# A change to a kernel

A Trainium2 kernel in raw Bass. Each change is traced through the code before it is run; then its result is given, and at the end why.

## The inputs

From the reference program:

~~~python
kernel_name = 'mk_conv_attn_hybrid_d2_conv_nchw128_r4_257eec'
~~~

The reference program's inputs, by name, type and shape:

~~~text
x: float32 [8, 32, 16, 16]
L0_conv_lin1_w: float32 [32, 32]
L0_conv_lin1_b: float32 [32]
L0_conv_dw_w: float32 [32, 1, 3, 3]
L0_conv_dw_b: float32 [32]
L0_conv_fc_in_w: float32 [32, 32]
L0_conv_mam_in_w: float32 [2, 32, 65]
L0_conv_mam_conv_w: float32 [2, 48, 4]
L0_conv_mam_conv_b: float32 [2, 48]
L0_conv_mam_dt_bias: float32 [2, 1]
L0_conv_mam_A_log: float32 [2, 1]
L0_conv_mam_D: float32 [2, 1]
L0_conv_mam_norm_w: float32 [2, 16]
L0_conv_mam_out_w: float32 [2, 16, 32]
L0_conv_fc_out_w: float32 [32, 32]
L0_conv_bn_g: float32 [32]
L0_conv_bn_b: float32 [32]
L0_conv_conv4_w: float32 [32, 32]
L0_conv_conv4_b: float32 [32]
L1_attn_W_Q: float32 [32, 32]
L1_attn_W_K: float32 [32, 32]
L1_attn_W_V: float32 [32, 32]
L1_ffn_router_w: float32 [32, 8]
L1_ffn_router_b: float32 [8]
L1_ffn_expert_w: float32 [8, 32, 32]
L1_ffn_expert_b: float32 [8, 32]
~~~

## The kernel

This version passes the check below. Parts that the changes do not touch are left out, as marked.

~~~python
from contextlib import ExitStack
import concourse.bass as bass
from concourse import mybir
F32 = mybir.dt.float32
BF16 = mybir.dt.bfloat16
ALU = mybir.AluOpType
ACT = mybir.ActivationFunctionType
AX_X = mybir.AxisListType.X
P = 128
B, C, H, W = 8, 32, 16, 16
L = H * W
BQ = P // C
BH = B // BQ
Q = 128
NC = L // Q
NBLK = BH * NC
N = BH * L
DIRS = 2
DI = 16
TAPS1 = 4
# ... lines 21 to 32 stand in the diff
           ("bn_avg", 128), ("bn_g", 1), ("bn_b", 1), ("conv4", 128), ("conv4_b", 1),
           ("centre", 128), ("mean32", 128), ("wq_t", 128), ("wk_t", 128), ("wv", 128),
           ("causal", 384)],
    "pd": [("router", 32), ("router_b", 128), ("experts", 256), ("experts_b", 128), ("rank", 128)],
}
def columns(pack):
    at, out = 0, {}
    for name, width in PACKS[pack]:
# ... lines 41 to 47 stand in the diff
            return ctx.enter_context(nc.sbuf_tensor(name, shape, dt))
        def sem(name):
            return ctx.enter_context(nc.semaphore(name))
        packs = {}
# ... lines 52 to 66 stand in the diff
        fold_w = sb("fold_w", [P, TAPS1, BQ, C])
        dt_w = sb("dt_w", [P, DIRS, BQ])
        pre = sb("pre", [P, 4, BH, L])
        tap3 = sb("tap3", [P, PAD, BH, L])
        s1 = sb("s1", [P, DIRS, BH, L])
        s2 = sb("s2", [P, DIRS, BH, L])
        cbd = sb("cbd", [P, DIRS, NBLK, BQ, Q])
        dt_raw = sb("dt_raw", [P, 32])
        dt_neg = sb("dt_neg", [P, 32])
        dt_exp = sb("dt_exp", [P, 32])
        dt_log = sb("dt_log", [P, 32])
        dt = sb("dt", [P, 32])
        dt_dir = sb("dt_dir", [P, DIRS, NBLK * BQ])
        neg_a = sb("neg_a", [P, 32])
        a_tok = sb("a_tok", [P, 32])
        da = sb("da", [P, 32])
        pfx = sb("pfx", [P, DIRS, BH, BQ, C])
        data1 = sb("data1", [P, DIRS, BQ * Q])
        lmat = sb("lmat", [P, 8, BQ * Q])
# ... lines 86 to 119 left out
        nmax = sb("nmax", [P, B, 2])
        prob = mmat[:, :, :, :].rearrange("p g q t -> p (g q t)")[:, 0:B * 384].rearrange("p (b t) -> p b t", b=B)
        probt = cbd[:, :, :, :, :].rearrange("p d k q t -> p (d k q t)")[:, 0:B * 384].rearrange("p (b t) -> p b t", b=B)
        den = sb("den", [P, B, NC])
        rden = sb("rden", [P, B, NC])
# ... lines 125 to 132 left out
        rank1 = sb("rank1", [P, BH, NC * BQ, E])
        best1 = sb("best1", [P, BH, NC * BQ])
        pick1 = sb("pick1", [P, BH, NC * BQ, E])
        rest = sb("rest", [P, BH, NC * BQ, E])
        top2 = sb("top2", [P, BH, NC * BQ])
        diff = sb("diff", [P, BH, NC * BQ])
        is2 = sb("is2", [P, BH, NC * BQ, E])
        rank2 = sb("rank2", [P, BH, NC * BQ, E])
        best2 = sb("best2", [P, BH, NC * BQ])
        pick2 = sb("pick2", [P, BH, NC * BQ, E])
        p2 = sb("p2", [P, BH, NC * BQ])
        psum2 = sb("psum2", [P, BH, NC * BQ])
        w1 = sb("w1", [P, BH, NC * BQ])
        w2 = sb("w2", [P, BH, NC * BQ])
        wsec = sb("wsec", [P, BH, NC * BQ, E])
        wfirst = sb("wfirst", [P, BH, NC * BQ, E])
        wtok = sb("wtok", [P, BH, NC * BQ, E])
        wtt = sb("wtt", [NC * BQ * E, BH, P])
        mix = lmat[:, :, :].rearrange("p g c -> p (g c)").rearrange("p (k e q c) -> p k e q c", k=NBLK, q=BQ, e=E)
# ... lines 152 to 159 stand in the diff
            "s1t_done dtbx_ready wbx_ready h_done h_copied y_done yd_ready yg_ready ysq_ready yms_done "
            "yln_ready yrs_ready yn_ready fold_done out_w_ready mq_ready o_done o_copied bn_stats_done "
            "bn_step bn_avg_done bn_var_ready bn_log bn_rs bn_scale_ready bn_shift_ready conv4_w_ready "
            "shift_done bias_ready conv4_done halved gate_ready x1_ready cen_done cen_ready csq_ready "
            "var_done l1_ready l1r_ready h1_ready q_done q_ready v_done v_copied bf_ready s_done nmax_ready "
            "prob_ready pt_done pt_copied o_att_done rden_ready normed_prob t2_ready cen2_done cen2_ready "
            "c2sq_ready var2_done l2_ready l2r_ready h2_ready router_done top1_ready is1_ready rank1_ready "
            "best1_ready pick1_ready rest_ready top2_ready diff_ready is2_ready rank2_ready best2_ready "
            "p2_ready psum2_ready w1_ready w2_ready wfirst_ready pick2_ready wsec_ready w_ready wt_done "
            "wt_copied e_done mix_ready summed last_summed mixed fin_ready".split())
        S = {n: sem(n) for n in names}
        block = ctx.enter_context(nc.Block())
        def blk_of(d, bh, step):
            return NC * bh + (step if d == 0 else NC - 1 - step)
        groups = [(d, bh, step) for d in range(DIRS) for bh in range(BH) for step in range(NC)]
        DT, CUM, HC, PB = 0, 32, 64, 192
        small = bank[7]
        dt_ps = small[:, DT:DT + 32]
        cum_ps = small[:, CUM:CUM + 32].rearrange("p (d g) -> p d g", d=DIRS)
        h_ps = small[:, HC:HC + DIRS * BH * C].rearrange("p (d b c) -> p d b c", d=DIRS, b=BH)
        pb_ps = small[:, PB:PB + BH * Q].rearrange("p (b q) -> p b q", b=BH)
        proj_bank = [bank[2], bank[3], bank[4], bank[5]]
        t_bank = bank[6]
        unit_bank = [bank[5], bank[4]]
# ... lines 184 to 194 stand in the diff
            return ap.rearrange("p (k q) -> p k q", q=Q)
        def half(ap, bh):
            return ap[:, L * bh:L * bh + L]
        def back(ap):
            n = ap.shape[-1]
            return ap[:, n - 1::-1] if len(ap.shape) == 2 else ap[:, :, n - 1::-1]
        def spread(ap, shape):
            names = "p a b"[:2 * len(ap.shape) - 1]
            parts = names.split()
# ... lines 204 to 224 stand in the diff
                    .then_inc(S["data1_ready"], 1)
            for q in range(BQ):
                pool.tensor_scalar(data1[:, 1, Q * q:Q * q + Q], packs["rev"], 1.0, None, ALU.mult)\
                    .then_inc(S["data1_ready"], 1)
            for s in range(1, TAPS1):
                pool.wait_ge(S["centred"], 3)
                pool.wait_ge(S["tap3_ready"], s)
                if s > 1:
                    pool.wait_ge(S["tapped3"], s - 1)
                pool.tensor_tensor(pre[:, 3, :, 0:L - s], tap3[:, s - 1, :, s:L], pre[:, 3, :, 0:L - s], ALU.add)\
                    .then_inc(S["tapped3"], 1)
            pool.wait_ge(S["pc_in"], 16)
            pool.tensor_scalar(idb[:, :], packs["ident"], 1.0, None, ALU.mult).then_inc(S["bf_ready"], 1)
            pool.tensor_scalar(caus[:, :], packs["causal"], 1.0, None, ALU.mult).then_inc(S["bf_ready"], 1)
            pool.wait_ge(S["x_in"], 16)
            pool.tensor_scalar(b_half[:, :], packs["conv4_b"], 0.5, None, ALU.mult).then_inc(S["halved"], 1)
            pool.tensor_scalar(x_half[:, :], x4[:, :], 0.5, None, ALU.mult).then_inc(S["halved"], 1)
            for k in range(NC):
                pool.wait_ge(S["mix_ready"], BQ)
                pool.tensor_tensor(mix[:, k, 0:E // 2, :, :], mix[:, k, 0:E // 2, :, :], mix[:, k, E // 2:E, :, :], ALU.add)\
                    .then_inc(S["summed"], 1)
# ... lines 246 to 265 stand in the diff
            act.activation(neg_a[:, :], packs["a_log"], ACT.Exp).then_inc(S["neg_a_ready"], 1)
            def centre_tap(n):
                act.wait_ge(S["proj_done"], PROJ_ORDER.index(n) + 1)
                act.activation(pre[:, n, :, :], proj_bank[n][:, :].rearrange("p (b l) -> p b l", b=BH), ACT.Copy,
                               scale=packs["tap_col"][:, TAPS1 * n + PAD:TAPS1 * n + TAPS1])\
                   .then_inc(S["centred"], 1)
            def other_taps(n):
                for s in range(1, TAPS1):
                    col = TAPS1 * n + PAD - s
                    act.activation(tap3[:, s - 1, :, :], proj_bank[n][:, :].rearrange("p (b l) -> p b l", b=BH),
                                   ACT.Copy, scale=packs["tap_col"][:, col:col + 1]).then_inc(S["tap3_ready"], 1)
            act.wait_ge(S["dt_step"], 2)
            act.activation(dt_exp[:, :], dt_neg[:, :], ACT.Exp).then_inc(S["dt_exp_done"], 1)
            act.wait_ge(S["dt_exp_done"], 1)
            act.activation(dt_log[:, :], dt_exp[:, :], ACT.Ln, bias=1.0).then_inc(S["dt_log_done"], 1)
            act.wait_ge(S["a_ready"], 1)
            act.activation(da[:, :], a_tok[:, :], ACT.Exp).then_inc(S["da_ready"], 1)
            centre_tap(0)
            centre_tap(2)
            act.wait_ge(S["cum_done"], 2)
            for d in range(DIRS):
                for bh in range(BH):
                    k = blk_of(d, bh, 1)
                    act.activation(pfx[:, d, bh, :, :], spread(cum_ps[:, d, BQ * k:BQ * k + BQ], [P, BQ, C]),
                                   ACT.Exp).then_inc(S["pfx_ready"], 1)
            act.preload_act_table(ACT.Silu)
            def silu(n):
                d, g = n // 2, n % 2
                if n == FOLDED:
                    act.wait_ge(S["proj_done"], PROJ_ORDER.index(n) + 1)
                    src = proj_bank[n][:, :].rearrange("p (b l) -> p b l", b=BH)
                else:
                    if n == 3:
                        act.wait_ge(S["tapped3"], PAD)
                    else:
                        act.wait_ge(S["tapped"], PAD * (n // 2 + 1))
                    src = pre[:, n, :, :]
                act.activation((s1, s2)[g][:, d, :, :], src, ACT.Silu, bias=packs["conv_b"][:, n:n + 1])\
# ... lines 304 to 310 stand in the diff
                                       ACT.Copy).then_inc(S["cbd_act"], 1)
            def state_copy(d, bh):
                act.wait_ge(S["h_done"], BH * d + bh + 1)
                act.activation(hst[:, d, bh, :], h_ps[:, d, bh, :], ACT.Copy).then_inc(S["h_copied"], 1)
            silu(0)
            silu(1)
            centre_tap(3)
            other_taps(3)
            silu(2)
            state_copy(0, 0)
            state_copy(0, 1)
            silu(3)
            act.preload_act_table_set("natural_log_exp_and_others")
            def square(u):
                d, bh = u // BH, u % BH
                act.wait_ge(S["yg_ready"], u + 1)
                act.activation(ysq[:, d, bh, :], yg[:, d, bh, :], ACT.Square).then_inc(S["ysq_ready"], 1)
            def rms(u):
                d, bh = u // BH, u % BH
                act.wait_ge(S["yms_done"], u + 1)
                act.activation(yln[:, d, bh, :], half(unit_bank[u % 2], 1), ACT.Ln, bias=eps[:, :]).then_inc(S["yln_ready"], 1)
                act.wait_ge(S["yln_ready"], u + 1)
                act.activation(yrs[:, d, bh, :], yln[:, d, bh, :], ACT.Exp, scale=-0.5).then_inc(S["yrs_ready"], 1)
            act.wait_ge(S["eps_ready"], 1)
# ... lines 335 to 344 left out
            for bh in range(BH):
                act.wait_ge(S["bn_stats_done"], bh + 1)
                act.activation(osb[:, bh, :], bank[bh][:, 0:L], ACT.Copy).then_inc(S["o_copied"], 1)
            act.wait_ge(S["bn_var_ready"], 1)
            act.activation(bn_v[:, 1:2], bn_v[:, 0:1], ACT.Ln, scale=-1.0, bias=eps[:, :]).then_inc(S["bn_log"], 1)
# ... lines 350 to 353 left out
            for bh in range(BH):
                act.wait_ge(S["conv4_done"], bh + 1)
                act.activation(gate[:, bh, :], bank[2 + bh][:, 0:L], ACT.Tanh, bias=bn_v[:, 5:6], scale=0.5)\
# ... lines 357 to 361 left out
            for bh in range(BH):
                act.wait_ge(S["var_done"], bh + 1)
                act.activation(l1[:, bh, :], bank[6 + bh][:, 0:L], ACT.Ln, bias=eps[:, :]).then_inc(S["l1_ready"], 1)
                act.wait_ge(S["l1_ready"], bh + 1)
                act.activation(l1r[:, bh, :], l1[:, bh, :], ACT.Exp, scale=-0.5).then_inc(S["l1r_ready"], 1)
            def probabilities(b):
                act.wait_ge(S["nmax_ready"], 2 * b + 2)
                sc = bank[3 + b % 3]
                act.activation(prob[:, b, 0:Q], sc[:, 0:Q], ACT.Exp, bias=nmax[:, b, 0:1],
                               accum_out=den[:, b, 0:1]).then_inc(S["prob_ready"], 1)
                act.activation(prob[:, b, Q:3 * Q], sc[:, Q:3 * Q], ACT.Exp, bias=nmax[:, b, 1:2],
                               accum_out=den[:, b, 1:2])\
                   .then_inc(S["prob_ready"], 1)
            def turned(b):
                act.wait_ge(S["pt_done"], b + 1)
                act.activation(probt[:, b, :], bank[6 + b % 2][:, 0:384], ACT.Copy).then_inc(S["pt_copied"], 1)
# ... lines 378 to 380 left out
            def ln2_root(bh):
                act.wait_ge(S["var2_done"], bh + 1)
                act.activation(l2[:, bh, :], bank[1 + bh][:, 0:L], ACT.Ln, bias=eps[:, :]).then_inc(S["l2_ready"], 1)
# ... lines 384 to 388 left out
            def w_copy(bh):
                act.wait_ge(S["wt_done"], bh + 1)
                act.activation(wtt[:, bh, :], wt_bank[bh][0:NC * BQ * E, 0:Q], ACT.Copy)\
                   .then_inc(S["wt_copied"], 1)
            def store_copy(k):
                act.wait_ge(S["mixed"], k + 1)
                act.activation(fin[:, k * Q:(k + 1) * Q], bank[k % 2 * 7][:, 0:Q], ACT.Copy)\
# ... lines 396 to 398 left out
            for b in range(2, B):
                probabilities(b)
                turned(b - 2)
            ln2_square(0)
            turned(6)
            turned(7)
            ln2_root(0)
            ln2_square(1)
            ln2_root(1)
            second_exp(0)
            w_copy(0)
            second_exp(1)
            store_copy(0)
            store_copy(1)
            w_copy(1)
            store_copy(2)
            store_copy(3)
        @block.tensor
        def _(pe):
            def keep_warm(n, scratch=7):
                for _ in range(n):
# ... lines 420 to 441 stand in the diff
                          packs["fc_out"][0:C, :], start=True, stop=True)
            pe.matmul(bank[6][:, 2 * P:3 * P], packs["wq_t"][0:C, :], packs["wk_t"][0:C, :],
                      start=True, stop=True).then_inc(S["fold_done"], 1)
            keep_warm(5, 7)
            pe.wait_ge(S["dt_w_ready"], 1)
            for bh in range(BH):
                pe.wait_ge(S["silu_done"], bh + 1)
                for c in range(NC):
                    k = NC * bh + c
                    mm = pe.matmul(dt_ps[:, 8 * k:8 * k + 8], o4[:, bh, PAD + Q * c:PAD + Q * c + Q],
                                   dt_w[:, :, :], start=True, stop=True)
            mm.then_inc(S["dt_done"], 1)
            def project(n):
                pe.wait_ge(S["proj_w_ready"], 1)
                pe.wait_ge(S["wc_copied"], 1)
                pe.matmul(proj_bank[n][:, :], proj_w[:, n, :, :], o4[:, :, PAD:PAD + L],
                          start=True, stop=True).then_inc(S["proj_done"], 1)
            def project_folded():
                pe.wait_ge(S["fold_w_ready"], 1)
                for k in range(TAPS1):
                    at = k if FOLDED < 2 else 2 * PAD - k
                    mm = pe.matmul(proj_bank[FOLDED][:, :], fold_w[:, k, :, :], o4[:, :, at:at + L],
                                   start=(k == 0), stop=(k == TAPS1 - 1))
                mm.then_inc(S["proj_done"], 1)
            def decay_sums():
                pe.wait_ge(S["a_ready"], 1)
                for d in range(DIRS):
                    pe.matmul(cum_ps[:, d, :], packs["tri"][:, P * d:P * d + P],
                              a_tok[:, :].rearrange("p (k d q) -> p d k q", d=DIRS, q=BQ)[:, d, :, :],
                              start=True, stop=True).then_inc(S["cum_done"], 1)
            def transposed(d):
                pe.wait_ge(S["s1_ready"], d + 1)
                if d == 0:
                    pe.wait_ge(S["out_w_ready"], DIRS)
                    pe.wait_ge(S["mq_ready"], 1)
                else:
                    pe.wait_ge(S["dtbx_ready"], 1)
                    pe.wait_ge(S["wbx_ready"], BH)
                for k in range(NBLK):
                    mm = pe.transpose(t_bank[:, Q * k:Q * k + Q], s1[:, d, k // NC, Q * (k % NC):Q * (k % NC) + Q],
                                      packs["ident"])
                mm.then_inc(S["s1t_done"], 1)
            def decays(i):
                d, bh, step = groups[i]
# ... lines 486 to 492 stand in the diff
                    col = 8 * k + 4 * d + q
                    mm = pe.transpose(dab_bank[i % 2][:, Q * q:Q * q + Q],
                                      da[:, col:col + 1].to_broadcast([P, P]),
                                      packs["ident"] if d == 0 else packs["rev"])
                mm.then_inc(S["dab_done"], 1)
            def products(i):
                d, bh, step = groups[i]
                k = blk_of(d, bh, step)
                pe.wait_ge(S["s1_ready"], d + 1)
                pe.wait_ge(S["cbd_dve"], len(CBD_DVE) * (d + 1))
                pe.wait_ge(S["cbd_act"], len(CBD_ACT) * (d + 1))
                if i < 2:
                    pe.wait_ge(S["tapped"], PAD)
                    pe.wait_ge(S["s2_ready"], 1)
                else:
                    pe.wait_ge(S["m_ready"], i - 1)
                c = cbd[:, d, k, :, :]
                pe.matmul(g_bank[i % 2][:, :], s1[:, d, bh, Q * (k % NC):Q * (k % NC) + Q],
                          c if d == 0 else back(c), start=True, stop=True).then_inc(S["g_done"], 1)
            def prefix_rows(d):
# ... lines 513 to 516 left out
                for bh in range(BH):
                    mm = pe.transpose(pb_ps[:, bh, :], pfx[:, d, bh, :, :].rearrange("p q c -> p (q c)"),
                                      packs["ident"])
                mm.then_inc(S["pfxb_done"], 1)
            def states(d, bh):
# ... lines 522 to 527 left out
                for q in range(BQ):
                    mm = pe.matmul(h_ps[C * q:C * q + C, d, bh, :], dtbx[:, d, k, q, :], wbx[:, d, bh, q, :],
                                   start=True, stop=True)
                mm.then_inc(S["h_done"], 1)
            def outputs(i):
                d, bh, step = groups[i]
                k = blk_of(d, bh, step)
                if i == 0:
                    pe.wait_ge(S["tap3_ready"], PAD)
                elif i == 2:
                    pe.wait_ge(S["tapped"], PAD * 2)
# ... lines 539 to 545 left out
                for q in range(BQ):
                    y = unit_bank[i // 2 % 2][C * q:C * q + C, Q * (k % NC):Q * (k % NC) + Q]
                    m = mmat[:, i, q, :]
                    mm = pe.matmul(y, dtbx[:, d, k, q, :], m if d == 0 else back(m), start=True, stop=(step == 0))
                    if step == 1:
                        r = slice(C * q, C * q + DI)
                        mm = pe.matmul(y, hst[r, d, bh, :], cpfx[r, d, bh, :], start=False, stop=True)
                mm.then_inc(S["y_done"], 1)
            def mean_squares(u):
                d, bh = u // BH, u % BH
                pe.wait_ge(S["ysq_ready"], u + 1)
                pe.matmul(half(unit_bank[u % 2], 1), packs["mean16"], ysq[:, d, bh, :], start=True, stop=True)\
# ... lines 558 to 598 left out
            def mixer_out(d, bh):
# ... lines 600 to 602 left out
                mm = pe.matmul(bank[bh][:, 0:L], out_w[:, d, :], yn[:, d, bh, :], start=(d == 0), stop=(d == 1))
                if d == 1:
                    mm.then_inc(S["o_done"], 1)
# ... lines 606 to 636 left out
            def values(bh):
                pe.wait_ge(S["h1_ready"], bh + 1)
                for c in range(NC):
                    mm = pe.matmul(bank[6 + bh][:, Q * c:Q * c + Q], h1[:, bh, Q * c:Q * c + Q], packs["wv"],
                                   start=True, stop=True)
                mm.then_inc(S["v_done"], 1)
# ... lines 643 to 658 left out
            def turn(b):
# ... lines 660 to 664 left out
                for k in range(3):
                    mm = pe.transpose(bank[6 + b % 2][:, Q * k:Q * k + Q], prob[:, b, Q * k:Q * k + Q], packs["ident"])
                mm.then_inc(S["pt_done"], 1)
# ... lines 668 to 686 left out
            def route_bias(bh):
                pe.wait_ge(S["pd_in"], 16)
                pe.wait_ge(S["ones_ready"], 1)
# ... lines 690 to 692 left out
            def route(bh):
                pe.wait_ge(S["h2_ready"], bh + 1)
                for c in range(NC):
                    mm = pe.matmul(bank[1 + bh][:, BQ * E * c:BQ * E * (c + 1)], h2[:, bh, Q * c:Q * c + Q],
                                   packs["router"], start=False, stop=(c == NC - 1))
                mm.then_inc(S["router_done"], 1)
            def experts(j):
# ... lines 700 to 702 left out
                if j == 0:
                    pe.wait_ge(S["pt_copied"], B)
                if j >= 4:
                    pe.wait_ge(S["mix_ready"], j - 3)
                for i in range(2):
                    mm = pe.matmul(e_bank[q][:, 256 * i:256 * i + 256], h2[r, bh, Q * i:Q * i + Q],
                                   packs["experts"][r, :], start=True, stop=True)
                mm.then_inc(S["e_done"], 1)
            def weights_turned(bh):
                pe.wait_ge(S["w_ready"], bh + 1)
                pe.transpose(wt_bank[bh][0:NC * BQ * E, 0:Q], wtok[:, bh, :, :], packs["ident"])\
                  .then_inc(S["wt_done"], 1)
            def mixed(k):
# ... lines 716 to 724 left out
                pe.matmul(o, packs["ident"], t2[:, bh, Q * (k % NC):Q * (k % NC) + Q], start=False, stop=False)
# ... lines 726 to 733 left out
                for e in range(terms):
                    mm = pe.matmul(o, mix[:, k, e, :, :], packs["ident"], start=False, stop=(e == terms - 1))
                mm.then_inc(S["mixed"], 1)
# ... lines 737 to 741 left out
            for b in range(1, B):
# ... lines 743 to 762 left out
            experts(0)
            experts(1)
            route_bias(1)
            experts(2)
            route(1)
            experts(3)
            keep_warm(4, 0)
            weights_turned(0)
            experts(4)
            experts(5)
            experts(6)
            experts(7)
            mixed(0)
            mixed(1)
            weights_turned(1)
            mixed(2)
            mixed(3)
        @block.vector
        def _(dve):
# ... lines 782 to 811 stand in the diff
                              mask_q.to_broadcast([P, DIRS, BQ]), ALU.mult).then_inc(S["dt_w_ready"], 1)
            dve.tensor_tensor(proj_w[:, :, :, :],
                              wc[:, 0:128].rearrange("p (n o c) -> p n o c", n=4, o=1).to_broadcast([P, 4, BQ, C]),
                              packs["mask4"].rearrange("p (n q c) -> p n q c", n=1, c=1).to_broadcast([P, 4, BQ, C]),
                              ALU.mult).then_inc(S["proj_w_ready"], 1)
            dve.wait_ge(S["fold_done"], 1)
            dve.wait_ge(S["pc_in"], 16)
            for d in range(DIRS):
                dve.scalar_tensor_tensor(out_w[:, d, :], bank[6][:, P * d:P * d + P], packs["norm_w"][:, d:d + 1],
                                         packs["mask"], ALU.mult, ALU.mult).then_inc(S["out_w_ready"], 1)
# ... lines 822 to 827 stand in the diff
            dve.wait_ge(S["proj_w_ready"], 1)
            dve.tensor_tensor(fold_w[:, :, :, :],
                              proj_w[:, FOLDED:FOLDED + 1, :, :].to_broadcast([P, TAPS1, BQ, C]),
                              packs["taps"].rearrange("p (k o c) -> p k o c", o=1, c=C).to_broadcast([P, TAPS1, BQ, C]),
                              ALU.mult).then_inc(S["fold_w_ready"], 1)
            dve.wait_ge(S["dt_log_done"], 1)
            dve.scalar_tensor_tensor(dt[:, :], dt_raw[:, :], 0.0, dt_log[:, :], ALU.max, ALU.add)\
               .then_inc(S["dt_ready"], 1)
            dve.wait_ge(S["dt_ready"], 1)
            dve.wait_ge(S["neg_a_ready"], 1)
            dve.scalar_tensor_tensor(a_tok[:, :], dt[:, :], -1.0, neg_a[:, :], ALU.mult, ALU.mult)\
               .then_inc(S["a_ready"], 1)
            dve.tensor_copy(dt_dir[:, :, :].rearrange("p d (k q) -> p k d q", q=BQ),
                            dt[:, :].rearrange("p (k d q) -> p k d q", d=DIRS, q=BQ)).then_inc(S["dt_dir_ready"], 1)
            dve.wait_ge(S["da_ready"], 1)
            dve.tensor_tensor(da[:, :], da[:, :], packs["keep_da"], ALU.mult).then_inc(S["da_masked"], 1)
            def tap(n, s):
                if s == 1:
                    dve.wait_ge(S["centred"], n // 2 + 1)
                else:
                    dve.wait_ge(S["tapped"], PAD * (n // 2) + s - 1)
                src = proj_bank[n][:, :].rearrange("p (b l) -> p b l", b=BH)
                to, of = (slice(s, L), slice(0, L - s)) if n < 2 else (slice(0, L - s), slice(s, L))
                col = TAPS1 * n + PAD - s
                dve.scalar_tensor_tensor(pre[:, n, :, to], src[:, :, of], packs["tap_col"][:, col:col + 1],
# ... lines 853 to 859 stand in the diff
                       .then_inc(S["cbd_dve"], 1)
            def scan(i):
                d = groups[i][0]
                dve.wait_ge(S["dab_done"], i + 1)
                if i == 0 or i == 4:
                    dve.wait_ge(S["data1_ready"], BQ * (d + 1))
                dve.tensor_tensor_scan(lmat[:, i, :], dab_bank[i % 2][:, :], data1[:, d, :], 0.0,
                                       ALU.mult, ALU.add).then_inc(S["scanned"], 1)
            def times(i):
                dve.wait_ge(S["g_done"], i + 1)
                dve.wait_ge(S["scanned"], i + 1)
                dve.tensor_tensor(mmat[:, i, :, :], g_bank[i % 2][:, :].rearrange("p (q t) -> p q t", q=BQ),
                                  lmat[:, i, :].rearrange("p (q t) -> p q t", q=BQ), ALU.mult)\
                   .then_inc(S["m_ready"], 1)
            def weigh(d):
                dve.wait_ge(S["s1t_done"], d + 1)
                dve.wait_ge(S["dt_dir_ready"], 1)
                dve.tensor_tensor(dtbx[:, d, :, :, :].rearrange("p k q c -> p (k q) c"),
                                  t_bank[:, :].rearrange("p (k c) -> p k c", c=C),
# ... lines 879 to 893 left out
            def gated(u):
                d, bh = u // BH, u % BH
                dve.wait_ge(S["y_done"], 2 * (u + 1))
                dve.scalar_tensor_tensor(yd[:, d, bh, :], s1[:, d, bh, :], packs["skip_d"][:, d:d + 1],
                                         half(unit_bank[u % 2], 0), ALU.mult, ALU.add).then_inc(S["yd_ready"], 1)
# ... lines 899 to 952 left out
            dve.scalar_tensor_tensor(bn_mv[:, 1:2], bn_mv[:, 0:1], bn_mv[:, 0:1], bn_mv[:, 1:2], ALU.mult, ALU.add)\
# ... lines 954 to 967 left out
            dve.scalar_tensor_tensor(bn_v[:, 5:6], bank[7][:, 2:3], -0.5, b_half[:, :], ALU.mult, ALU.add)\
               .then_inc(S["bias_ready"], 1)
            dve.wait_ge(S["halved"], 2)
            for bh in range(BH):
                dve.wait_ge(S["gate_ready"], bh + 1)
                dve.scalar_tensor_tensor(x1[:, bh, :], gate[:, bh, :], 3.0, half(x_half[:, :], bh), ALU.add, ALU.mult)\
# ... lines 974 to 1000 left out
            def residual(bh):
                dve.wait_ge(S["o_att_done"], BQ * (bh + 1))
                dve.tensor_tensor(t2[:, bh, :], bank[1 + bh][:, 0:L], x1[:, bh, :], ALU.add).then_inc(S["t2_ready"], 1)
# ... lines 1004 to 1030 left out
            def find_rest(bh):
                dve.wait_ge(S["pick1_ready"], bh + 1)
                dve.scalar_tensor_tensor(rest[:, bh, :, :], pick1[:, bh, :, :], MASKED, logits[bh],
                                         ALU.mult, ALU.add).then_inc(S["rest_ready"], 1)
# ... lines 1035 to 1048 left out
            def find_psum2(bh):
                dve.wait_ge(S["p2_ready"], bh + 1)
                dve.tensor_scalar(psum2[:, bh, :], p2[:, bh, :], 1.0, None, ALU.add).then_inc(S["psum2_ready"], 1)
# ... lines 1052 to 1067 left out
            def find_weights(bh):
                dve.wait_ge(S["wsec_ready"], bh + 1)
                dve.wait_ge(S["wfirst_ready"], bh + 1)
                dve.tensor_tensor(wtok[:, bh, :, :], wsec[:, bh, :, :], wfirst[:, bh, :, :], ALU.add).then_inc(S["w_ready"], 1)
            def weighted(q, blks):
# ... lines 1073 to 1077 left out
                dve.tensor_tensor(mix[:, blks[0]:blks[0] + n, :, q, :],
                                  e_bank[q][:, :].rearrange("p (k e c) -> p k e c", k=NC, e=E)[:, c0:c0 + n, :, :],
                                  w4[:, c0:c0 + n, q, :].rearrange("p k (e o) -> p k e o", o=1).to_broadcast([P, n, E, C]),
# ... lines 1081 to 1084 left out
            for b in range(1, B - 1):
# ... lines 1086 to 1136 left out
            dve.tensor_tensor(mix[:, 3, 0:E // 2, :, :], mix[:, 3, 0:E // 2, :, :], mix[:, 3, E // 2:E, :, :], ALU.add)\
               .then_inc(S["last_summed"], 1)
def pack_inputs(inp):
    import numpy as np
    f = np.float32
    g = {k: np.asarray(v) for k, v in inp.items()}
    get = lambda n: g["L0_conv_" + n]
    rows = np.arange(P)
    img, ch = rows // C, rows % C
    def rep(a):
        return np.tile(a.reshape(C, -1), (BQ, 1))
    def bd(a):
        n = a.shape[1]
        o = np.zeros((P, BQ * n), f)
        for q in range(BQ):
            o[C * q:C * q + C, n * q:n * q + n] = a
        return o
    def top(a):
        o = np.zeros((P, a.shape[1]), f)
        o[:C] = a
        return o
    def upper(cols):
        o = np.zeros((P, DIRS), f)
        for d in range(DIRS):
            for q in range(BQ):
# ... lines 1162 to 1176 stand in the diff
    for d in range(DIRS):
        taps[d, 0] = np.concatenate([cw[d, 16:32], cw[d, 0:16]]).T
        taps[d, 1, :, :DI] = cw[d, 32:48].T
        taps[d, 1, TAPS1 - 1, DI:] = 1.0
        conv_b[:, :, 2 * d] = np.concatenate([cb[d, 16:32], cb[d, 0:16]])
        conv_b[:, :DI, 2 * d + 1] = cb[d, 32:48]
    v["taps"] = np.tile(taps[FOLDED // 2, FOLDED % 2].reshape(1, -1), (P, 1))
    v["tap_col"] = np.tile(taps.transpose(3, 0, 1, 2).reshape(C, 16), (BQ, 1))
    v["conv_b"] = conv_b.reshape(P, 4)
    v["mask4"] = (img[:, None] == np.arange(BQ)[None]).astype(f)
    per_unit = lambda a: np.tile(np.broadcast_to(a.reshape(1, DIRS, 1), (NBLK, DIRS, BQ)).reshape(1, -1), (P, 1))
    v["dt_bias"], v["a_log"] = per_unit(get("mam_dt_bias")), per_unit(get("mam_A_log"))
    keep = np.ones((P, NBLK, DIRS, BQ), f)
    keep[0, :, 0] = 0.0
    keep[P - 1, :, 1] = 0.0
    v["keep_da"] = keep.reshape(P, 32)
    v["skip_d"] = upper([np.full(DI, get("mam_D")[d, 0], f) for d in range(DIRS)])
    r, t = rows[:, None], rows[None]
    v["tri"] = np.concatenate([(r <= t), (r >= t)], 1).astype(f)
    wo = get("mam_out_w")
    v["out_t"] = np.zeros((P, 2 * P), f)
    for d in range(DIRS):
        for q in range(BQ):
            v["out_t"][:C, P * d + C * q + DI:P * d + C * q + C] = wo[d].T
    v["fc_out"] = top(np.tile(get("fc_out_w"), (1, BQ)))
    v["norm_w"] = upper(list(get("mam_norm_w")))
    same = img[:, None] == img[None]
    v["mask"] = same.astype(f)
    v["mean16"] = (same & (ch[:, None] >= DI)).astype(f) / f(DI)
    v["bn_avg"] = (ch[:, None] == ch[None]).astype(f) / f(BQ)
    v["bn_g"], v["bn_b"], v["conv4_b"] = rep(get("bn_g")), rep(get("bn_b")), rep(get("conv4_b"))
    v["conv4"] = bd(get("conv4_w"))
    v["mean32"] = same.astype(f) / f(C)
    v["centre"] = np.eye(P, dtype=f) - v["mean32"]
    v["wq_t"] = top(np.tile(g["L1_attn_W_Q"].T, (1, BQ)))
    v["wk_t"] = top(np.tile(g["L1_attn_W_K"].T, (1, BQ)))
    v["wv"] = bd(g["L1_attn_W_V"])
    tri = np.where(t > r, f(MASKED), f(0.0)).astype(f)
    v["causal"] = np.concatenate([tri, np.zeros((P, P), f), tri], 1)
    v["router"] = bd(g["L1_ffn_router_w"])
    v["router_b"] = np.tile(g["L1_ffn_router_b"].reshape(1, E), (P, 16))
    v["experts"] = np.tile(g["L1_ffn_expert_w"].transpose(1, 0, 2).reshape(C, E * C), (BQ, 1))
    eb = np.zeros((BQ, E, BQ, C), f)
    for q in range(BQ):
        eb[q, :, q] = g["L1_ffn_expert_b"]
    v["experts_b"] = np.tile(eb.reshape(BQ * E, P), (BQ, 1))
# ... lines 1223 to 1231 stand in the diff
    import numpy as np
    import concourse.bacc as _bacc
    from concourse import mybir as _mybir
    from concourse.bass_utils import run_bass_kernel_spmd as _run
    arrays = pack_inputs(inputs)
    nc = _bacc.Bacc("TRN2", target_bir_lowering=False, num_devices=1)
    args = [nc.dram_tensor(f"in_{n}", a.shape, _mybir.dt.float32, kind="ExternalInput").ap()
            for n, a in arrays.items()]
    out = nc.dram_tensor("out_0", (P, N), _mybir.dt.float32, kind="ExternalOutput").ap()
    program(nc, *args, out)
    r = _run(nc, [{f"in_{n}": a for n, a in arrays.items()}], core_ids=[0])
    o = r.results[0]["out_0"]
    return np.ascontiguousarray(o.reshape(BQ, C, BH, H, W).transpose(2, 0, 1, 3, 4).reshape(B, C, H, W))
~~~

## The check

Each version is built for the chip and then run in the instruction-level simulator with its race detector on. The run must end, and the outputs must be finite and agree with the reference within bounds. A version can fail by a data race, a semaphore race, a deadlock, NaN or inf, wrong values, a read of memory that it has not written, or a refusal by the build. The simulator fills memory that was never written with NaN and refuses most reads of bytes that still belong to an earlier tile.

## Change 1, to the kernel above

~~~diff
--- before.py
+++ after.py
@@ -21,12 +21,16 @@
 FOLDED = 1
 PAD = TAPS1 - 1
 HP, WP = H + 2, W + 2
+SHIFTS = 3
+IMROWS = SHIFTS * C + SHIFTS
+PACK_ROWS = {"pw": C}
 E = 8
 EPS = 1e-5
 MASKED = -1.0e30
 PACKS = {
-    "pa": [("lin1", 128), ("ident", 128), ("lin1_b", 1), ("dw", 9), ("dw_b", 1)],
-    "pb": [("fc_in_t", 128), ("mam_in", 130), ("taps", TAPS1 * C), ("tap_col", 16), ("mask4", 4), ("conv_b", 4),
+    "pa": [("lin1", 32), ("dw", 96), ("dw_b", 1), ("mask4", 4)],
+    "pw": [("fc_in_t", 128), ("mam_in", 130)],
+    "pb": [("ident", 128), ("taps", TAPS1 * C), ("tap_col", 16), ("conv_b", 4),
            ("dt_bias", 32), ("a_log", 32), ("keep_da", 32), ("skip_d", 2), ("rev", 128),
            ("tri", 256)],
     "pc": [("out_t", 256), ("fc_out", 128), ("norm_w", 2), ("mask", 128), ("mean16", 128),
@@ -41,7 +45,7 @@
         out[name] = (at, at + width)
         at += width
     return out, at
-def program(nc, x_in, pa_in, pb_in, pc_in, pd_in, out):
+def program(nc, x_in, im_in, pa_in, pw_in, pb_in, pc_in, pd_in, out):
     ctx = ExitStack()
     with ctx:
         def sb(name, shape, dt=F32):
@@ -52,15 +56,13 @@
         tiles = {}
         for pack in PACKS:
             where, width = columns(pack)
-            tiles[pack] = sb(pack, [P, width])
+            tiles[pack] = sb(pack, [PACK_ROWS.get(pack, P), width])
             for name, (a, b) in where.items():
                 packs[name] = tiles[pack][:, a:b]
         x4 = sb("x4", [P, N])
         warm = sb("warm", [P, 512], BF16)
-        o1p = sb("o1p", [P, BH, HP, WP])
-        diag = sb("diag", [P, 9, P])
-        conv = sb("conv", [P, 2, BH, L])
-        convs = sb("convs", [P, BH, L])
+        im = sb("im", [IMROWS, B, HP * W])
+        conv_w = sb("conv_w", [IMROWS, SHIFTS, C])
         o4 = sb("o4", [P, BH, L + 2 * PAD])
         wc = sb("wc", [P, 130])
         proj_w = sb("proj_w", [P, 4, BQ, C])
@@ -152,8 +154,8 @@
         fin = sb("fin", [P, N])
         bank = [ctx.enter_context(nc.psum_tensor(f"bank{i}", [P, 512], F32)) for i in range(8)]
         names = (
-            "x_in pa_in pb_in pc_in pd_in stored warmed zeroed ones_ready eps_ready lin1_done lin1_copied "
-            "diag_ready conv_part taps_done conv_summed silu_done wc_done wc_copied dt_w_ready proj_w_ready "
+            "x_in im0_in im1_in pa_in pw_in pb_in pc_in pd_in stored warmed zeroed ones_ready eps_ready "
+            "conv_w_ready conv_done silu_done wc_done wc_copied dt_w_ready proj_w_ready "
             "fold_w_ready dt_done proj_done tap3_ready tapped3 centred tapped s1_ready s2_ready cbd_dve "
             "cbd_act dt_step dt_exp_done dt_log_done dt_ready dt_dir_ready neg_a_ready a_ready da_ready "
             "da_masked cum_done pfx_ready pfxb_done cpfx_ready data1_ready dab_done scanned g_done m_ready "
@@ -184,11 +186,8 @@
         dab_bank = [bank[0], bank[1]]
         g_bank = [bank[2], bank[3]]
         e_bank = [bank[3], bank[4], bank[5], bank[6]]
-        lin1_bank = [bank[0], bank[3]]
         conv_bank = [bank[1], bank[4]]
         wt_bank = [bank[7], bank[1]]
-        PE_TAPS = [0, 1, 2, 3]
-        DVE_TAPS = [4, 5, 6, 7, 8]
         PROJ_ORDER = [0, 2, 1, 3]
         CBD_DVE, CBD_ACT = [0, 1], [2, 3]
         def blocks(ap):
@@ -204,21 +203,21 @@
             return ap.rearrange(f"{' '.join(parts[:-1])} ({parts[-1]} o) -> {' '.join(parts)} o", o=1).to_broadcast(shape)
         @block.sync
         def _(sp):
-            sp.dma_start(x4[:, :], x_in).then_inc(S["x_in"], 16)
+            for bh in range(BH):
+                sp.dma_start(im[:, BQ * bh:BQ * bh + BQ, :], im_in[:, BQ * bh:BQ * bh + BQ, :]).then_inc(S[f"im{bh}_in"], 16)
             sp.dma_start(tiles["pb"][:, :], pb_in).then_inc(S["pb_in"], 16)
             sp.dma_start(tiles["pc"][:, :], pc_in).then_inc(S["pc_in"], 16)
             sp.dma_start(tiles["pd"][:, :], pd_in).then_inc(S["pd_in"], 16)
+            sp.dma_start(x4[:, :], x_in).then_inc(S["x_in"], 16)
             for k in range(NBLK):
                 sp.wait_ge(S["fin_ready"], k + 1)
                 sp.dma_start(out[:, k * Q:(k + 1) * Q], fin[:, k * Q:(k + 1) * Q]).then_inc(S["stored"], 16)
             sp.wait_ge(S["stored"], 16 * NBLK)
         @block.gpsimd
         def _(pool):
-            pool.memset(o1p[:, :, :, :], 0.0).then_inc(S["zeroed"], 1)
             pool.memset(o4[:, :, :], 0.0).then_inc(S["zeroed"], 1)
             pool.memset(cbd[:, :, :, :, :], 0.0).then_inc(S["zeroed"], 1)
             pool.memset(ones[:, :], 1.0).then_inc(S["ones_ready"], 1)
-            pool.wait_ge(S["pa_in"], 16)
             pool.wait_ge(S["pb_in"], 16)
             for q in range(BQ):
                 pool.tensor_scalar(data1[:, 0, Q * q:Q * q + Q], packs["ident"], 1.0, None, ALU.mult)\
@@ -246,20 +245,15 @@
         @block.scalar
         def _(act):
             act.dma_start(tiles["pa"][:, :], pa_in).then_inc(S["pa_in"], 16)
+            act.dma_start(tiles["pw"][:, :], pw_in).then_inc(S["pw_in"], 16)
             act.preload_act_table(ACT.Silu)
+            act.wait_ge(S["wc_done"], 1)
+            act.activation(wc[:, :], bank[2][:, 0:130], ACT.Copy).then_inc(S["wc_copied"], 1)
             act.wait_ge(S["zeroed"], 1)
             act.wait_ge(S["pa_in"], 16)
             for bh in range(BH):
-                act.wait_ge(S["lin1_done"], bh + 1)
-                act.activation(o1p[:, bh, 1:H + 1, 1:W + 1],
-                               lin1_bank[bh][:, 0:L].rearrange("p (h w) -> p h w", h=H),
-                               ACT.Identity, bias=packs["lin1_b"]).then_inc(S["lin1_copied"], 1)
-            act.wait_ge(S["wc_done"], 1)
-            act.activation(wc[:, :], bank[2][:, 0:130], ACT.Copy).then_inc(S["wc_copied"], 1)
-            act.wait_ge(S["zeroed"], 2)
-            for bh in range(BH):
-                act.wait_ge(S["conv_summed"], bh + 1)
-                act.activation(o4[:, bh, PAD:PAD + L], convs[:, bh, :], ACT.Silu, bias=packs["dw_b"])\
+                act.wait_ge(S["conv_done"], bh + 1)
+                act.activation(o4[:, bh, PAD:PAD + L], conv_bank[bh][:, 0:L], ACT.Silu, bias=packs["dw_b"])\
                    .then_inc(S["silu_done"], 1)
             act.preload_act_table_set("natural_log_exp_and_others")
             act.wait_ge(S["pb_in"], 16)
@@ -304,7 +298,7 @@
                    .then_inc(S["s2_ready" if g else "s1_ready"], 1)
                 if g:
                     act.wait_ge(S["s2_ready"], d + 1)
-                    act.wait_ge(S["zeroed"], 3)
+                    act.wait_ge(S["zeroed"], 2)
                     for q in CBD_ACT:
                         r = slice(C * q, C * q + DI)
                         act.activation(cbd[r, d, :, q, :], blocks(s2[r, d, :, :].rearrange("p b l -> p (b l)")),
@@ -420,22 +414,16 @@
                     pe.matmul(bank[scratch][:, :], warm[:, 0:P], warm[:, :], start=True, stop=True)
             pe.wait_ge(S["warmed"], 1)
             keep_warm(8, 7)
-            pe.wait_ge(S["pa_in"], 16)
-            pe.wait_ge(S["x_in"], 16)
-            for bh in range(BH):
-                pe.matmul(lin1_bank[bh][:, 0:L], packs["lin1"], half(x4[:, :], bh), start=True, stop=True)\
-                  .then_inc(S["lin1_done"], 1)
-            pe.wait_ge(S["pb_in"], 16)
-            pe.matmul(bank[2][:, 0:130], packs["fc_in_t"][0:C, :], packs["mam_in"][0:C, :],
-                      start=True, stop=True).then_inc(S["wc_done"], 1)
-            pe.wait_ge(S["diag_ready"], len(PE_TAPS))
-            for bh in range(BH):
-                pe.wait_ge(S["lin1_copied"], bh + 1)
-                for i, t in enumerate(PE_TAPS):
-                    mm = pe.matmul(conv_bank[bh][:, 0:L], diag[:, t, :],
-                                   o1p[:, bh, t // 3:t // 3 + H, t % 3:t % 3 + W],
-                                   start=(i == 0), stop=(i == len(PE_TAPS) - 1))
-                mm.then_inc(S["conv_part"], 1)
+            pe.wait_ge(S["pw_in"], 16)
+            pe.matmul(bank[2][:, 0:130], packs["fc_in_t"], packs["mam_in"], start=True, stop=True).then_inc(S["wc_done"], 1)
+            pe.wait_ge(S["conv_w_ready"], 1)
+            for bh in range(BH):
+                pe.wait_ge(S[f"im{bh}_in"], 16)
+                for r in range(SHIFTS):
+                    for q in range(BQ):
+                        mm = pe.matmul(conv_bank[bh][C * q:C * q + C, 0:L], conv_w[:, r, :],
+                                       im[:, BQ * bh + q, W * r:W * r + L], start=(r == 0), stop=(r == SHIFTS - 1))
+                mm.then_inc(S["conv_done"], 1)
             pe.wait_ge(S["pc_in"], 16)
             for d in range(DIRS):
                 pe.matmul(bank[6][:, P * d:P * d + P], packs["out_t"][0:C, P * d:P * d + P],
@@ -486,7 +474,7 @@
                 k = blk_of(d, bh, step)
                 if i < 2:
                     pe.wait_ge(S["da_masked"], 1)
-                    pe.wait_ge(S["conv_summed"], 2)
+                    pe.wait_ge(S["silu_done"], 2)
                 else:
                     pe.wait_ge(S["scanned"], i - 1)
                 for q in range(BQ):
@@ -782,30 +770,9 @@
             dve.memset(warm[:, :], 0.0).then_inc(S["warmed"], 1)
             dve.memset(eps[:, :], EPS).then_inc(S["eps_ready"], 1)
             dve.wait_ge(S["pa_in"], 16)
-            for t in PE_TAPS:
-                dve.tensor_scalar(diag[:, t, :], packs["ident"], packs["dw"][:, t:t + 1], None, ALU.mult)\
-                   .then_inc(S["diag_ready"], 1)
-            steps = 0
-            for i, t in enumerate(DVE_TAPS):
-                for bh in range(BH):
-                    win = o1p[:, bh, t // 3:t // 3 + H, t % 3:t % 3 + W]
-                    to = conv[:, i % 2, bh, :].rearrange("p (h w) -> p h w", h=H)
-                    if i == 0:
-                        dve.wait_ge(S["lin1_copied"], bh + 1)
-                        dve.tensor_scalar(to, win, packs["dw"][:, t:t + 1], None, ALU.mult)\
-                           .then_inc(S["taps_done"], 1)
-                    else:
-                        dve.wait_ge(S["taps_done"], steps - 1)
-                        dve.scalar_tensor_tensor(to, win, packs["dw"][:, t:t + 1],
-                                                 conv[:, (i + 1) % 2, bh, :].rearrange("p (h w) -> p h w", h=H),
-                                                 ALU.mult, ALU.add).then_inc(S["taps_done"], 1)
-                    steps += 1
-            for bh in range(BH):
-                dve.wait_ge(S["conv_part"], bh + 1)
-                dve.wait_ge(S["taps_done"], steps - 1 + bh)
-                dve.tensor_tensor(convs[:, bh, :], conv_bank[bh][:, 0:L],
-                                  conv[:, (len(DVE_TAPS) + 1) % 2, bh, :], ALU.add).then_inc(S["conv_summed"], 1)
-            dve.wait_ge(S["pb_in"], 16)
+            dve.tensor_tensor(conv_w[:, :, :], packs["dw"][0:IMROWS, :].rearrange("p (r c) -> p r c", r=SHIFTS),
+                              packs["lin1"][0:IMROWS, :].rearrange("p (o c) -> p o c", o=1)
+                              .to_broadcast([IMROWS, SHIFTS, C]), ALU.mult).then_inc(S["conv_w_ready"], 1)
             dve.wait_ge(S["wc_copied"], 1)
             mask_q = packs["mask4"].rearrange("p (o q) -> p o q", o=1)
             dve.tensor_tensor(dt_w[:, :, :], spread(wc[:, 128:130], [P, DIRS, BQ]),
@@ -822,6 +789,7 @@
             dve.scalar_tensor_tensor(mq[:, :], bank[6][:, 2 * P:3 * P], float(C) ** -0.5, packs["mask"],
                                      ALU.mult, ALU.mult).then_inc(S["mq_ready"], 1)
             dve.wait_ge(S["dt_done"], 1)
+            dve.wait_ge(S["pb_in"], 16)
             dve.tensor_tensor(dt_raw[:, :], dt_ps, packs["dt_bias"], ALU.add).then_inc(S["dt_step"], 1)
             dve.wait_ge(S["dt_step"], 1)
             dve.scalar_tensor_tensor(dt_neg[:, :], dt_raw[:, :], -1.0, dt_raw[:, :], ALU.mult, ALU.min).then_inc(S["dt_step"], 1)
@@ -853,7 +821,7 @@
                                          pre[:, n, :, to], ALU.mult, ALU.add).then_inc(S["tapped"], 1)
             def own_rows(d):
                 dve.wait_ge(S["s2_ready"], d + 1)
-                dve.wait_ge(S["zeroed"], 3)
+                dve.wait_ge(S["zeroed"], 2)
                 for q in CBD_DVE:
                     r = slice(C * q, C * q + DI)
                     dve.tensor_copy(cbd[r, d, :, q, :], blocks(s2[r, d, :, :].rearrange("p b l -> p (b l)")))\
@@ -1162,15 +1130,22 @@
                 o[C * q + DI:C * q + C, d] = cols[d]
         return o
     v = {}
-    v["lin1"] = bd(get("lin1_w"))
+    lin1 = np.zeros((P, C), f)
+    lin1[:SHIFTS * C] = np.tile(get("lin1_w"), (SHIFTS, 1))
+    lin1[SHIFTS * C:IMROWS] = get("lin1_b")[None]
+    v["lin1"] = lin1
+    dw = get("dw_w").reshape(C, 3, SHIFTS).transpose(2, 1, 0).reshape(SHIFTS, 3 * C)
+    v["dw"] = np.zeros((P, 3 * C), f)
+    v["dw"][:SHIFTS * C] = np.repeat(dw, C, axis=0)
+    v["dw"][SHIFTS * C:IMROWS] = dw
     v["ident"] = np.eye(P, dtype=f)
     v["rev"] = np.eye(P, dtype=f)[::-1]
-    v["lin1_b"], v["dw_b"], v["dw"] = rep(get("lin1_b")), rep(get("dw_b")), rep(get("dw_w").reshape(C, 9))
-    v["fc_in_t"] = top(np.tile(get("fc_in_w").T, (1, BQ)))
+    v["dw_b"] = rep(get("dw_b"))
+    v["fc_in_t"] = np.tile(get("fc_in_w").T, (1, BQ))
     win = get("mam_in_w")
     z, xs, bm, cm, dt = (win[:, :, a:b] for a, b in ((0, 16), (16, 32), (32, 48), (48, 64), (64, 65)))
-    v["mam_in"] = top(np.concatenate(
-        [np.concatenate([bm[d], xs[d], cm[d], z[d]], 1) for d in range(DIRS)] + [dt[0], dt[1]], 1))
+    v["mam_in"] = np.concatenate(
+        [np.concatenate([bm[d], xs[d], cm[d], z[d]], 1) for d in range(DIRS)] + [dt[0], dt[1]], 1)
     cw, cb = get("mam_conv_w"), get("mam_conv_b")
     taps = np.zeros((DIRS, 2, TAPS1, C), f)
     conv_b = np.zeros((BQ, C, 4), f)
@@ -1223,9 +1198,14 @@
     v["rank"] = np.tile((E - np.arange(E, dtype=f)).reshape(1, E), (P, 16))
     arrays = {"x4": np.ascontiguousarray(
         g["x"].reshape(BH, BQ, C, L).transpose(1, 2, 0, 3).reshape(P, N))}
+    xp = np.zeros((C + 1, B, HP, WP), f)
+    xp[:C, :, 1:H + 1, 1:W + 1] = g["x"].transpose(1, 0, 2, 3)
+    xp[C, :, 1:H + 1, 1:W + 1] = 1.0
+    moved = [xp[:, :, :, s:s + W].reshape(C + 1, B, HP * W) for s in range(SHIFTS)]
+    arrays["im"] = np.ascontiguousarray(np.concatenate([m[:C] for m in moved] + [m[C:] for m in moved], 0))
     for pack, parts in PACKS.items():
         for name, width in parts:
-            assert v[name].shape == (P, width), (name, v[name].shape)
+            assert v[name].shape == (PACK_ROWS.get(pack, P), width), (name, v[name].shape)
         arrays[pack] = np.ascontiguousarray(np.concatenate([v[name] for name, _ in parts], 1).astype(f, copy=False))
     return arrays
 def kernel(**inputs):
~~~

### Trace

1. The hunks in order.
- Constants: `SHIFTS=3`, `IMROWS=99`, `PACK_ROWS`. `ident` moves pa to pb, `mask4` pb to pa, `fc_in_t`/`mam_in` go to a new 32-row pack `pw`, `lin1` is 32 wide, `dw` 96.
- `program` takes `im_in` and `pw_in`; pack tiles get their own row counts.
- Tiles `o1p`, `diag`, `conv`, `convs` go; `im` [99,8,288] and `conv_w` [99,3,32] come.
- Semaphores: six removed; `im0_in im1_in pw_in conv_w_ready conv_done` added.
- `lin1_bank` and the tap lists go; `conv_bank` stays bank 1 and 4.
- SP: two `im` DMAs first, `x4` last. Pool: one memset and the `pa_in` wait go.
- ACT: a `pw` DMA, `wc` copied earlier, Silu straight from PSUM; `zeroed` counts drop by one.
- PE: 24 conv matmuls replace lin1 and the tap matmuls; `decays` waits on `silu_done`.
- DVE: one multiply replaces the diagonals and taps; the `pb_in` wait moves down.
- Host: new weights, `im`, shape assert.

2. Space. Removed tiles per partition: 2592+4608+4096+2048 = 13344 bytes. Added: `im` 8·288·4 = 9216 and `conv_w` 384. Packs pa+pb were 267+892 = 1159 columns; pa+pw+pb are 133+258+758 = 1149. SBUF use falls. One semaphore fewer is used as well.

3. Argument order. `arrays` holds x4, im, then the packs in `PACKS` order: pa, pw, pb, pc, pd. That is the order of `x_in, im_in, pa_in, pw_in, pb_in, pc_in, pd_in`. Shapes: `lin1` (128,32), `dw` (128,96), `mask4` (128,4), `fc_in_t` (32,128), `mam_in` (32,130), the last two matching `PACK_ROWS["pw"]` = 32. The assert holds.

4. Are the convolution's values the same? The old path is lin1 plus bias into the interior of a zeroed `o1p`, then tap t at row shift t//3 and column shift t%3. Now `dw_w.reshape(C,3,SHIFTS).transpose(2,1,0)` gives [s, r, o], so row s·32+c, column r·32+o holds dw[o, 3r+s]. `conv_w[row, r, o]` multiplies it by lin1_w[c, o]. Rows 96+s hold dw times lin1_b[o], against an image that is 1 inside and 0 in the border, so the padding stays zero after bias, as before. `im` rows run as three sets of 32 channels then three ones rows, which agrees with the weight rows. A moved plane has 18 rows of 16, so `W*r:W*r+L` selects rows r to r+15; r=0 is 0:256, r=1 is 16:272, r=2 is 32:288, ending exactly at 288. Image index `BQ*bh+q` agrees with x4's reshape (BH,BQ,…). The values agree.

5. Accumulation in one bank. For bh=0 the first trips write bank 1 partitions 0:32, 32:64, 64:96, 96:128 with start=True (r=0); the middle r=1 adds; the last, r=2 q=3, closes at partitions 96:128 and increments `conv_done`. Could a later start clear an earlier quadrant's bits? Per the Trainium skill's PSUM page, a first matmul clears the bank only across the quadrants it writes, and groups in different quadrants of one bank are independent. Each q has exactly one quadrant, so r=1 and r=2 add to the right sums. K=99 starts at partition 0, so the operands share one row tile; M=32 outputs start at legal column tiles 0, 32, 64, 96. Output is 256 fp32, half a bank.

6. PSUM reuse. ACT reads bank 1 after `conv_done` ≥ 1 while PE may write bank 4: different banks. After both, PE writes bank 6 (fold) and bank 7 (warm), neither read by Silu. Bank 4 returns as `proj_bank[2]`; the dt loop on PE has already waited `silu_done` ≥ 2. Bank 1 returns as `dab_bank[1]`, and `decays` waits `silu_done` 2. That replaces `conv_summed`, correctly, since ACT is now the reader. Bank 2 holds wc; ACT copies it, and `project` waits `wc_copied`. Banks 0 and 3 lost their early users.

7. Removed `pb_in` wait on PE. PE reads `ident`, `rev`, `tri` from pb. `decay_sums` waits `a_ready`; DVE posts that after `dt_raw`, which follows `dve.wait_ge(S["pb_in"], 16)`. `decays` waits `da_masked`, later on DVE. `transposed` waits `s1_ready`, posted by ACT after its own `pb_in` wait ahead of `neg_a`. So each printed early use is ordered through another engine; the later ident uses follow those on PE's queue.

8. DVE before its moved wait. `conv_w` reads dw and lin1 (pa, waited). `dt_w` and `proj_w` read `mask4`, now also in pa, and `wc` after `wc_copied`. `out_w` and `mq` read pc after `pc_in`. The first pb read is `dt_bias`, right after the wait; `taps`, `keep_da`, `tap_col` follow. The new multiply takes two SBUF inputs both starting at partition 0, [99,3,32] each, so it is legal on VectorE.

9. `zeroed`. Pool now posts 1 after the o4 memset and 2 after cbd. ACT waits 1 before Silu writes o4; `silu` and `own_rows` wait 2 before writing cbd. Does any printed wait still ask for 3? Both were changed to 2, so the count is reachable. PE reads the o4 halo after `silu_done`, which follows ACT's zeroed wait.

10. Pool without `pa_in`: `ident` and `rev` are both in pb, and `pb_in` is still waited. `x4` arriving last is covered by the `x_in` wait before `x_half`, its only printed reader now.

11. DMA semaphores. The two `im` halves have one semaphore each, as do pa and pw, so no two loads in flight share one. The Trainium skill's DMA page says only the full 16 proves landing, and every new wait asks 16. With 99 partitions fewer engines take part (11), yet the count still reaches 16. The second half is read only after `im1_in`.

12. Cycle check. DVE posts `warmed`; PE warms, waits `pw_in`, posts `wc_done`; ACT copies wc, posts `wc_copied`, waits `conv_done`. PE's conv waits `conv_w_ready`, posted by DVE before it waits `wc_copied`. Nothing in this chain waits on its own successor. Copy and Silu run with the Silu table preloaded; the activation page lists Copy as filler in every set.

13. Weighing. The left-out lines are unseen, and a removed name used there cannot be ruled out, though nothing printed points to one. The riskiest new access is the interleaved four-quadrant accumulation into bank 1, closed by the quadrant-wise clearing and by `start=(r == 0)`. Next is PE's indirect `pb_in` ordering, closed by `a_ready` and `da_masked`. No fault was found, so the forecast is a pass.

Verdict before the run: it passes the check (chance of passing: 88 in 100).

### Result

The version passed the check.

## Why change 1 passed

A near version failed with a semaphore race:

~~~text
SemaphoreRace: PE (I-299) waits for semaphore $101 im_in >= 16, which can be met by SP (I-52) (incremented it to 16) and also by SP (I-53) (incremented it to 32): on hardware the wait may pass after either.
~~~

From that version to this one:

~~~diff
--- before.py
+++ after.py
@@ -155,5 +155,5 @@
         bank = [ctx.enter_context(nc.psum_tensor(f"bank{i}", [P, 512], F32)) for i in range(8)]
         names = (
-            "x_in im_in pa_in pw_in pb_in pc_in pd_in stored warmed zeroed ones_ready eps_ready "
+            "x_in im0_in im1_in pa_in pw_in pb_in pc_in pd_in stored warmed zeroed ones_ready eps_ready "
             "conv_w_ready conv_done silu_done wc_done wc_copied dt_w_ready proj_w_ready "
             "fold_w_ready dt_done proj_done tap3_ready tapped3 centred tapped s1_ready s2_ready cbd_dve "
@@ -205,5 +205,5 @@
         def _(sp):
             for bh in range(BH):
-                sp.dma_start(im[:, BQ * bh:BQ * bh + BQ, :], im_in[:, BQ * bh:BQ * bh + BQ, :]).then_inc(S["im_in"], 16)
+                sp.dma_start(im[:, BQ * bh:BQ * bh + BQ, :], im_in[:, BQ * bh:BQ * bh + BQ, :]).then_inc(S[f"im{bh}_in"], 16)
             sp.dma_start(tiles["pb"][:, :], pb_in).then_inc(S["pb_in"], 16)
             sp.dma_start(tiles["pc"][:, :], pc_in).then_inc(S["pc_in"], 16)
@@ -419,5 +419,5 @@
             pe.wait_ge(S["conv_w_ready"], 1)
             for bh in range(BH):
-                pe.wait_ge(S["im_in"], 16 * (bh + 1))
+                pe.wait_ge(S[f"im{bh}_in"], 16)
                 for r in range(SHIFTS):
                     for q in range(BQ):
~~~

The place that could most easily have broken is the pair of `im` loads. SP issues both with no wait between them, and PE reads image half `bh` as soon as its wait passes.

In the near version both DMAs raised one `im_in` by 16, and PE waited `16 * (bh + 1)`. The message names the first wait, `im_in >= 16`, which SP (I-52, count 16) or SP (I-53, count 32) could meet. Reaching 16 therefore did not show that the first half had landed.

In this version each load has its own semaphore, `S[f"im{bh}_in"]`, raised by exactly 16, and PE waits `16` on that one. Only one DMA can meet each wait.

The deciding rule is in the message and on the skill's DMA page alike: two DMAs in flight sharing one semaphore can fill each other's count, because up to 16 engines finish independently, so each in-flight buffer that is waited for alone needs its own. Stale reads on a chip from the near version were not run here.

The rest of the new path holds as well: each `q` writes its own 32-partition quadrant with `start=(r == 0)`, and `silu_done` guards banks 1 and 4 before reuse.

The trace in hindsight. The forecast was right. Step 11 decided it: one semaphore per `im` half, each wait at 16, and the rule that only the full count proves landing; the near version's message confirms that this was the live risk. Step 1's count of 24 conv matmuls (12 per half) and step 2's byte sums recount correctly. The pass settles step 13's open doubt about removed names in left-out lines, as far as the build and simulator go. Step 13 ranked the bank accumulation as riskiest, while the run's nearest failure was the semaphore count that step 11 closes.

To carry over. When one load is split into two DMAs issued back to back, check that each piece has its own completion semaphore, or that every wait on a shared one asks for the full 32. A count of 16 on a semaphore that both pieces raise does not show which piece landed; only the full 32 shows that both have.
